# A change to a kernel

A Trainium2 kernel in raw Bass. Each change is traced through the code before it is run; then its result is given, and at the end why.

## The kernel

This version passes the check below. Parts that the changes do not touch are left out, as marked.

~~~python
import concourse.bass as bass
from concourse import mybir
from contextlib import ExitStack
def mixed_block_kernel(nc, x, ids, ctx_t, wqkv_t, wo_t, wr_t, wexp, ln1, ln2, ln2_col, decay, decay_row, bonus, w1_t, w2_t, out):
    F = mybir.dt.float32
    R = mybir.dt.float32r
    BF = mybir.dt.bfloat16
    I32 = mybir.dt.int32
    U32 = mybir.dt.uint32
    ALU = mybir.AluOpType
    ACT = mybir.ActivationFunctionType
    AX = mybir.AxisListType.X
    P = 128
    D = 256
    KC = D // P
    N = x.shape[0]
    NT = N // P
    B = 4
    S = N // B
    TB = S // P
# ... lines 21 to 23 left out
    NE = wexp.shape[0]
# ... lines 25 to 27 left out
    NSLOT = (2 * N + NE * (P - 1)) // P
    NSE = NSLOT + NSLOT % 2
# ... lines 30 to 35 left out
    with ctx:
# ... lines 37 to 51 left out
        ident_b = sb(base, "ident_b", [P, P], BF)
        earlier = sb(base, "earlier", [P, P], BF)
# ... lines 54 to 56 left out
        causal_t = sb(base, "causal_t", [P, 3 * P], BF)
# ... lines 58 to 72 left out
        w_row = sb(base, "w_row", [KC, P])
        t_row = sb(base, "t_row", [KC, KC, S])
# ... lines 75 to 175 left out
        xg = sb(scope_m, "xg", [P, NSLOT, D])
# ... lines 177 to 190 left out
        p_st = sb(scope_c, "p_st", [P, B, KC, S + 1])
        q_st = sb(scope_c, "q_st", [P, B, KC, S + 1])
# ... lines 193 to 206 left out
        bank = [ctx.enter_context(nc.psum_tensor(f"bank{i}", [P, 512], F)) for i in range(8)]
        qk_dram = nc.dram_tensor("qk_dram", (B, 2, 2, P, KC * S), F, kind="Internal").ap()
# ... lines 209 to 219 left out
        dve_chain = sem("dve_chain")
# ... lines 221 to 260 left out
        parts_out = [sem(f"parts_out{b}") for b in range(B)]
        pack_in = [sem(f"pack_in{b}") for b in range(B)]
# ... lines 263 to 269 left out
        nm_in = [sem(f"nm_in{b}") for b in range(B)]
# ... lines 271 to 305 left out
        m_yc = sem("m_yc")
# ... lines 307 to 311 left out
        wkv_row = sem("wkv_row")
        c_e = sem("c_e")
        c_f = sem("c_f")
        c_ev = sem("c_ev")
        c_pq = sem("c_pq")
# ... lines 317 to 335 left out
        NP = B * H // 2
        HP = H // 2
        LEAD = 12
        NM_AT = {(b + 1) * HP - LEAD + 1: b for b in range(1, B)}
# ... lines 340 to 358 left out
        KEY_BANK = [4, 5, 7, 3]
        EXP_BANK = [6, 2, 6, 2]
# ... lines 361 to 364 left out
        def keys_of(b):
            return bank[KEY_BANK[b]][:, :].rearrange("p (k t) -> p k t", k=KC)
        @block.sync
        def _(sp):
# ... lines 369 to 373 left out
            for dst, src in ((ln1_sb, ln1), (ln2_row, ln2.to_broadcast([P, D])), (ln2_sb, ln2_col), (decay_sb, decay), (w_row, decay_row), (bonus_sb, bonus)):
                sp.dma_start(dst[:, :], src).then_inc(in_small, 16)
# ... lines 376 to 431 left out
            for e in range(RING, NE):
                done = sp.value_load(incl_i[0:1, e - RING:e - RING + 1], min_val=0, max_val=NSLOT)
                sp.wait_ge(m_y, done + 1)
                load_expert(e)
            sp.wait_ge(y_out, 16 * NSLOT)
# ... lines 437 to 447 left out
        def _(pool):
# ... lines 449 to 467 left out
            g.memset(ident_b[:, :], 0.0)
            g.memset(causal[:, :], 0.0)
            g.memset(causal_t[:, :], 0.0)
# ... lines 471 to 486 left out
            link(g.iota(t_row[:, :, :], pattern=[[0, KC], [1, S]], base=0, channel_multiplier=0,
                        allow_small_or_imprecise_dtypes=True))
            g.affine_select(out=t_row[:, :, :], in_=t_row[:, :, :], compare_op=ALU.not_equal, fill=0.0,
                            base=-1, pattern=[[1, KC], [0, S]], channel_multiplier=1)
            g.affine_select(out=ident_b[:, :], in_=ident_b[:, :], compare_op=ALU.not_equal, fill=1.0,
# ... lines 492 to 494 left out
            for c in (0, 2):
                g.affine_select(out=causal_t[:, c * P:(c + 1) * P], in_=causal_t[:, c * P:(c + 1) * P],
# ... lines 497 to 528 left out
                link(g.tensor_scalar(hi, lo.bitcast(F), 1.0, 0.0, ALU.mult, ALU.add))
                g.tensor_tensor(lo, lo.bitcast(F), hi.bitcast(F), ALU.subtract).then_inc(split_done, 1)
            for m in range(NP + HP):
                bt = ep_batch(m, EP_WO)
                if bt is not None:
                    tiles = slice(bt * TB, (bt + 1) * TB)
                    pool.wait_ge(stats_in[2], TB * (bt + 1))
                    link(g.tensor_scalar(rs_tmp[:, 2, tiles, 1], rs_tmp[:, 2, tiles, 1], EPS, 1.0, ALU.add, ALU.mult))
                    g.tensor_tensor(rs[:, 2, tiles], rs_tmp[:, 2, tiles, 1], neghalf[:, :], ALU.pow).then_inc(rstd_in[2], 1)
            def add_half(n):
                i, cols = n // 2, slice(n % 2 * P, (n % 2 + 1) * P)
                if i < NT:
                    g.tensor_tensor(x_sb[:, i, cols], x_sb[:, i, cols], res[:, i, cols], ALU.add).then_inc(x12_in, 1)
            pool.wait_ge(route_tok, 1)
            for u in range(2):
                pool.wait_ge(xn_out[u], 16 * (NT // 2))
            pool.wait_ge(stats_in[2], NT)
            for s in range(NSLOT):
                if s >= GATHERS:
                    pool.wait_ge(xg_in[s % GATHERS], 16 * (s // GATHERS))
                    add_half(s - GATHERS)
                g.indirect_dma_start(xg[:, s, :], None, xn_dram,
                                     bass.IndirectOffsetOnAxis(slot_tok[:, s:s + 1], 0))\
                    .then_inc(xg_in[s % GATHERS], 16)
            for e in range(RING, NE):
                split_expert(e)
            for s in range(NSLOT):
                pool.wait_ge(m_yc, s + 1)
                g.indirect_dma_start(y_dram, bass.IndirectOffsetOnAxis(y_row[:, s:s + 1], 0), xg[:, s, :], None)\
                    .then_inc(y_out, 16)
            def c_scale(i):
                last = rsqrt(3, i)
                link(last)
                last = g.tensor_scalar(rs_tmp[:, 3, i, 1:2], mv[:, 3, i, 0:1], rs[:, 3, i:i + 1], -1.0,
                                       ALU.mult, ALU.mult)
                last.then_inc(rstd_in[3], 1)
            def c_times_v(b):
                pool.wait_ge(c_e, b + 1)
                e = e_now[:, b % 2, :, :]
                link(g.tensor_scalar(e, e, E_MAX, 0.0, ALU.min, ALU.max))
                if b >= 2:
                    pool.wait_ge(c_ytr, TB * (b - 1))
                g.tensor_tensor(e_v[:, b % 2, :, :], e, values_of(b), ALU.mult).then_inc(c_ev, 1)
            def d_round_h(i):
                pool.wait_ge(d_inv_h, i + 1)
                h = q_h[:, i % H_BUF, :]
                g.tensor_tensor(q_deq[:, i, 0:1], q_unit[:, i, 0:1], wmean[:, 0:1], ALU.mult).then_inc(d_deq_h, 1)
                g.tensor_scalar(h, h, q_inv[:, i, 0:1], MAGIC, ALU.mult, ALU.add).then_inc(d_hr, 1)
            def d_round_g(i):
                pool.wait_ge(d_inv_g, i + 1)
                g.tensor_scalar(q_g[:, i % 3, :], q_g[:, i % 3, :], q_inv[:, i, 1:2], MAGIC,
                                ALU.mult, ALU.add).then_inc(d_gr, 1)
# ... lines 581 to 587 stand in the diff
            c_times_v(2)
            for i in range(2):
                rsqrt(4, i).then_inc(rstd_in[4], 1)
            c_times_v(3)
            for i in range(2, 5):
                rsqrt(4, i).then_inc(rstd_in[4], 1)
            for i in range(H_AHEAD):
                d_round_h(i)
                rsqrt(4, i + 5).then_inc(rstd_in[4], 1)
            for i in range(NT):
                d_round_g(i)
                if i + H_AHEAD < NT:
                    d_round_h(i + H_AHEAD)
        @block.scalar
        def _(act):
            a = nc.scalar
            act.wait_ge(in_ctx, 16)
            for k in range(KC):
                a.activation(ctx_hi[:, k, :], ctx_sb[:, k, :], ACT.Copy).then_inc(ctx_hi_in, 1)
            def a_first(i):
                act.wait_ge(a_tr, i + 1)
                if i >= 2:
                    act.wait_ge(a_up, 2 * (i - 1))
                a.activation(a_hi[:, i % 2, :, :].rearrange("p k n -> p (k n)"), bank[4][:, 0:D],
                             ACT.Copy).then_inc(a_hi_in, 1)
            def a_share(i):
                act.wait_ge(a_up, 2 * i + 1)
                if i >= 2:
                    act.wait_ge(a_act_in, i - 1)
                a.activation(a_u[:, i % 2, :], bank[0][:, 0:D], ACT.Copy, scale=emask[:, 0, i:i + 1]).then_inc(a_u0, 1)
            def a_shares2(i):
                act.wait_ge(a_down, 2 * i + 1)
                if i >= 2:
                    act.wait_ge(a_x, i - 1)
                for e in range(2):
                    last = a.activation(a_y[:, i % 2, e, :], bank[2][:, e * D:(e + 1) * D], ACT.Copy,
                                        scale=emask[:, e, i:i + 1])
                last.then_inc(a_y01, 1)
            def b_turned(i):
                act.wait_ge(b_tr, i + 1)
                a.activation(h_t[:, :, i * P:(i + 1) * P], bank[6][:, 0:D].rearrange("p (k n) -> p k n", k=KC),
                             ACT.Copy).then_inc(b_ht, 1)
            def b_high(m):
                b, qk = m // 2, m % 2
                act.wait_ge(b_qk, m + 1)
                if b >= 1:
                    act.wait_ge(parts_out[b - 1], 32)
                a.activation(qk_parts[:, qk, 0, :, :], bank[7][:, :].rearrange("p (k n) -> p k n", k=KC),
                             ACT.Copy, scale=(HD ** -0.5 if qk == 0 else 1.0)).then_inc(b_hi, 1)
            a_first(0)
            a_first(1)
            act.wait_ge(emask_in, 1)
# ... lines 640 to 679 left out
            for m in range(NP + HP):
                b, hp = m // HP, m % HP
                if m < NP:
                    for n in (2 * m, 2 * m + 1):
# ... lines 684 to 686 left out
                        a.activation(E_sb[:, n % E_RING, :], bank[4 + n % 2][:, 0:3 * P], ACT.Exp).then_inc(exp_done, 1)
                if m in NM_AT:
                    nm_copy(NM_AT[m])
                if m in P_AT:
                    b_high(P_AT[m])
                bt = ep_batch(m, EP_HT)
                if bt is not None:
                    act.wait_ge(ep_ht, bt + 1)
                    a.activation(ho_t[:, :, :, :].rearrange("p t k n -> p (t k n)"), bank[EP_Z][:, :], ACT.Copy)\
                        .then_inc(ep_htc, 1)
                if m == 0:
                    v_copy(0)
                if hp == V_AT and b + 1 < B:
                    v_copy(b + 1)
                gidx = quad_at(m)
                if gidx is not None:
                    act.wait_ge(av_done, 4 * (gidx + 1))
                    if gidx >= 4:
                        act.wait_ge(ep_ot, gidx // 4)
                    a.activation(o_t[:, gidx % 4, :], bank[6][:, 0:S], ACT.Copy).then_inc(o_copied, 1)
            act.wait_ge(gate_d, 1)
            a.activation(gate[:, 1, :], gate[:, 0, :], ACT.Exp).then_inc(gate_e, 1)
            def m_xhigh(s):
                act.wait_ge(m_tr, s + 1)
                if s >= 2:
                    act.wait_ge(m_u, s - 1)
                a.activation(xg_hi[:, s % 2, :, :].rearrange("p k n -> p (k n)"), bank[0][:, 0:D],
                             ACT.Copy).then_inc(m_xhi, 1)
            def m_silu(s):
                act.wait_ge(m_g, s + 1)
                a.activation(sil[:, s % 2, :], bank[1 + s % 2][:, :], ACT.Silu).then_inc(m_sil, 1)
            def m_ahigh(s):
                act.wait_ge(m_at, s + 1)
                a.activation(act_hi[:, s % 2, :, :].rearrange("p k n -> p (k n)"), bank[5][:, :],
                             ACT.Copy).then_inc(m_ahi, 1)
            def m_result(s):
                act.wait_ge(m_y, s + 2)
                a.activation(xg[:, s, :], bank[6 + s % 2][:, 0:D], ACT.Copy).then_inc(m_yc, 1)
            m_xhigh(0)
            m_xhigh(1)
            m_silu(0)
            for s in range(NSLOT):
                if s + 1 < NSLOT:
                    m_silu(s + 1)
                m_ahigh(s)
                if s + 2 < NSLOT:
                    m_xhigh(s + 2)
                m_result(s)
            a.preload_act_table_set("natural_log_exp_and_others")
            a.activation(w_exp[:, :], w_neg[:, :], ACT.Exp).then_inc(c_first, 1)
            a.activation(p_st[:, :, :, 0:1], ctx_sb[:, :, :].rearrange("p k (b t) -> p b k t", b=B)[:, :, :, 0:1],
                         ACT.Copy, scale=Q_FIRST).then_inc(c_first, 1)
            a.activation(q_st[:, :, :, 0:1], ctx_sb[:, :, :].rearrange("p k (b t) -> p b k t", b=B)[:, :, :, 0:1],
                         ACT.Copy, scale=0.0, bias=Q_FIRST).then_inc(c_first, 1)
# ... lines 741 to 753 stand in the diff
                    act.wait_ge(stats_in[4], i - 1)
                a.activation(c_rec[:, i % 2, :], bank[i % 2][:, D:2 * D], ACT.Ln).then_inc(c_ln, 1)
                act.wait_ge(c_ln, i + 1)
                a.activation(c_rec[:, i % 2, :], c_rec[:, i % 2, :], ACT.Exp, scale=-1.0).then_inc(c_guess, 1)
            def c_norm(i):
                act.wait_ge(rstd_in[3], i + 1)
                if i >= 2:
                    act.wait_ge(c_tr, i - 1)
                a.activation(hc[:, i % 2, :], x_sb[:, i, :], ACT.Identity, scale=rs[:, 3, i:i + 1],
                             bias=rs_tmp[:, 3, i, 1:2]).then_inc(c_h, 1)
            for i in range(2):
                c_norm(i)
            c_exp(0)
            for i in range(2, 4):
                c_norm(i)
            c_exp(1)
            c_norm(4)
# ... lines 771 to 781 stand in the diff
            a.preload_act_table(ACT.Gelu)
            def d_h_copy(i):
                act.wait_ge(d_htr, i + 1)
                if i >= 2:
                    act.wait_ge(d_up, 2 * (i - 1))
                a.activation(q_ht[:, i % 2, :, :].rearrange("p k n -> p (k n)"), bank[6][:, 0:D],
                             ACT.Copy, bias=-MAGIC).then_inc(d_htc, 1)
            def d_gelu_of(i):
                act.wait_ge(d_deq_h, i + 1)
                if i >= 3:
                    act.wait_ge(d_gtr, i - 2)
                for c in range(2):
                    act.wait_ge(d_up, 2 * i + c + 1)
                    a.activation(q_g[:, i % 3, c * 512:(c + 1) * 512], bank[2 + c][:, :], ACT.Gelu,
                                 scale=q_deq[:, i, 0:1]).then_inc(d_gelu, 1)
            def d_g_copy(i):
                act.wait_ge(d_gtr, i + 1)
                if i >= 2:
                    act.wait_ge(d_down, i - 1)
                for c in range(2):
                    last = a.activation(q_gt[:, i % 2, 4 * c:4 * c + 4, :].rearrange("p k n -> p (k n)"),
                                        bank[4 + c][:, :], ACT.Copy, bias=-MAGIC)
                last.then_inc(d_gtc, 1)
            d_h_copy(0)
            for step in range(NT + 2):
                if step < NT:
                    d_gelu_of(step)
                if step + 1 < NT:
                    d_h_copy(step + 1)
                if step >= 2:
                    d_g_copy(step - 2)
        @block.vector
        def _(dve):
            v = nc.vector
            chain = [0]
            def link(ins):
                chain[0] += 1
                ins.then_inc(dve_chain, 1)
                dve.wait_ge(dve_chain, chain[0])
            def stats(kind, i, src):
                link(v.bn_stats(stat6[:, i % 2, :], src))
                v.bn_aggr(mv[:, kind, i, :], stat6[:, i % 2, :]).then_inc(stats_in[kind], 1)
            def normalise(dst, kind, i, src, factor=None):
                return v.tensor_scalar(dst, src, mv[:, kind, i, 0:1],
                                       rs[:, kind, i:i + 1] if factor is None else factor,
                                       ALU.subtract, ALU.mult)
            def a_norm(i):
                dve.wait_ge(rstd_in[0], i + 1)
                if i >= 2:
                    dve.wait_ge(a_tr, i - 1)
                normalise(a_h[:, i % 2, :], 0, i, x_sb[:, i, :]).then_inc(a_h_in, 1)
            dve.wait_ge(in_x[0], 16)
# ... lines 834 to 853 left out
            v.tensor_scalar(w_row[:, :], w_row[:, :], -1.0, 0.0, ALU.mult, ALU.min).then_inc(wkv_row, 1)
# ... lines 855 to 905 left out
            def quantise(step):
                j = step // 3
                raw, dst = ((w1_raw, w1q), (w2_raw, w2q))[j]
# ... lines 909 to 912 left out
                else:
                    last = v.tensor_scalar(dst[:, :, :].rearrange("p k n -> p (k n)"), raw, MAGIC, None, ALU.subtract)
# ... lines 915 to 1040 left out
            for m in range(NP + HP):
                for at, piece in ((EP_BASE, ep_scale), (EP_OT, ep_norm), (EP_WO, ep_top), (EP_WO, ep_add),
                                  (EP_RMS, ep_rms)):
                    bt = ep_batch(m, at)
                    if bt is not None and (bt < B - 1 or at < EP_WO or piece is ep_top):
# ... lines 1046 to 1056 left out
            dve.wait_ge(ep_lgc, B)
# ... lines 1058 to 1083 left out
            ep_add(B - 1)
            for c in range(2):
                if c == 1:
                    ep_rms(B - 1)
# ... lines 1088 to 1098 left out
            link(v.tensor_tensor(cmp_s[:, :, :], iota_s[:, :, :], incl[:, :].unsqueeze(1).to_broadcast([P, NSE, NE]),
                                 ALU.is_ge))
            link(v.tensor_reduce(slot_ef[:, :], cmp_s[:, :, :], AX, ALU.add))
            v.tensor_copy(incl_i[:, :], incl[:, :])
            v.tensor_scalar(slot_e[:, :], slot_ef[:, :], float(NE - 1), 1.0, ALU.min, ALU.add)
            link(v.tensor_scalar(ring_f[:, :], slot_ef[:, :], float(NE - 1), None, ALU.min))
            for e in range(RING, NE, RING):
                link(v.tensor_scalar(wrap_f[:, :], slot_ef[:, :], float(e), float(RING), ALU.is_ge, ALU.mult))
                link(v.tensor_tensor(ring_f[:, :], ring_f[:, :], wrap_f[:, :], ALU.subtract))
            v.tensor_scalar(slot_r[:, :], ring_f[:, :], float(WE), None, ALU.mult).then_inc(route_pos, 1)
            dve.wait_ge(gate_e, 1)
            link(v.tensor_scalar(gate[:, 0, :], gate[:, 1, :], 1.0, None, ALU.add))
            link(v.reciprocal(gate[:, 2, :], gate[:, 0, :]))
            v.tensor_tensor(gate[:, 3, :], gate[:, 1, :], gate[:, 2, :], ALU.mult)
            def m_xlow(s):
                dve.wait_ge(m_xhi, s + 1)
                v.tensor_tensor(xg_lo[:, s % 2, :, :].rearrange("p k n -> p (k n)"), bank[0][:, 0:D],
                                xg_hi[:, s % 2, :, :].rearrange("p k n -> p (k n)").bitcast(F), ALU.subtract)\
                    .then_inc(m_xlo, 1)
            def m_alow(s):
                dve.wait_ge(m_ahi, s + 1)
                v.tensor_tensor(act_lo[:, s % 2, :, :].rearrange("p k n -> p (k n)"), bank[5][:, :],
                                act_hi[:, s % 2, :, :].rearrange("p k n -> p (k n)").bitcast(F), ALU.subtract)\
                    .then_inc(m_alo, 1)
            def m_gate(s):
                dve.wait_ge(m_sil, s + 1)
                dve.wait_ge(m_u, s + 1)
                v.tensor_tensor(act_m[:, s % 2, :], sil[:, s % 2, :], bank[3 + s % 2][:, :], ALU.mult).then_inc(m_act, 1)
            for s in range(2):
                m_xlow(s)
            m_gate(0)
            for s in range(NSLOT):
                m_alow(s)
                if s + 1 < NSLOT:
                    m_gate(s + 1)
                if s + 2 < NSLOT:
                    m_xlow(s + 2)
            def c_combine(i):
                dve.wait_ge(yc_in[i % YB], 16 * (i // YB + 1))
                if i == 0:
                    dve.wait_ge(x12_in, 2 * NT)
                for c in range(2):
                    link(v.scalar_tensor_tensor(x_sb[:, i, :], yc[:, i % YB, c, :], gate[:, 2 + c, i:i + 1],
                                                x_sb[:, i, :], ALU.mult, ALU.add))
                link(v.bn_stats(stat6[:, i % 2, :], x_sb[:, i, :]))
                v.bn_aggr(mv[:, 3, i, :], stat6[:, i % 2, :]).then_inc(stats_in[3], 1)
            def c_scans(b):
                dve.wait_ge(c_f, b + 1)
                if b == 0:
                    dve.wait_ge(c_first, 3)
                f = bank[EXP_BANK[b]][:, :].rearrange("p (k t) -> p k t", k=KC)
                fv = keys_of(b)
# ... lines 1151 to 1156 stand in the diff
                                                fv[:, k, :], 0.0, ALU.mult, ALU.add)
                last.then_inc(c_pq, 1)
            def c_result(i):
                dve.wait_ge(c_guess, i + 1)
                r, low = c_rec[:, i % 2, :], c_low[:, i % 2, :]
                link(v.tensor_tensor(low, bank[i % 2][:, D:2 * D], r, ALU.mult))
                link(v.scalar_tensor_tensor(r, low, 2.0, r, ALU.subtract, ALU.mult))
                link(v.tensor_tensor(low, bank[i % 2][:, 0:D], r, ALU.mult))
                link(v.tensor_tensor(x_sb[:, i, :], x_sb[:, i, :], low, ALU.subtract))
                link(v.bn_stats(stat6[:, i % 2, :], x_sb[:, i, :]))
                v.bn_aggr(mv[:, 4, i, :], stat6[:, i % 2, :]).then_inc(stats_in[4], 1)
            def d_h_scales(i):
                dve.wait_ge(rstd_in[4], i + 1)
                if i >= H_BUF:
                    dve.wait_ge(d_htr, i - H_BUF + 1)
                h = q_h[:, i % H_BUF, :]
                link(normalise(h, 4, i, x_sb[:, i, :]))
                link(v.tensor_reduce(q_top[:, i, 0:1], h, AX, ALU.max, apply_absolute_value=True))
                link(v.tensor_scalar(q_unit[:, i, 0:1], q_top[:, i, 0:1], EPS, 1.0 / 127.0, ALU.max, ALU.mult))
                v.reciprocal(q_inv[:, i, 0:1], q_unit[:, i, 0:1]).then_inc(d_inv_h, 1)
            def d_g_scales(i):
                dve.wait_ge(d_gelu, 2 * (i + 1))
                link(v.tensor_reduce(q_top[:, i, 1:2], q_g[:, i % 3, :], AX, ALU.max, apply_absolute_value=True))
                link(v.tensor_scalar(q_unit[:, i, 1:2], q_top[:, i, 1:2], EPS, 1.0 / 127.0, ALU.max, ALU.mult))
                v.reciprocal(q_inv[:, i, 1:2], q_unit[:, i, 1:2]).then_inc(d_inv_g, 1)
            def d_last(i):
                dve.wait_ge(d_down, i + 1)
                dve.wait_ge(d_deq_g, i + 1)
                if i >= 2:
                    dve.wait_ge(out_done[i % 2], 16 * (i // 2))
                v.scalar_tensor_tensor(x_out[:, i % 2, :], bank[7 - i % 2 * 7][:, 0:D],
                                       q_deq[:, i, 1:2], x_sb[:, i, :], ALU.mult, ALU.add).then_inc(d_out, 1)
            for i in range(5):
                c_combine(i)
            c_scans(0)
            for i in range(5, 7):
                c_combine(i)
            c_scans(1)
            c_combine(7)
            for i in range(2):
                c_result(i)
            c_scans(2)
            for i in range(2, 4):
                c_result(i)
            c_scans(3)
            for i in range(4, NT):
                c_result(i)
                if i < 4 + H_AHEAD:
                    d_h_scales(i - 4)
            for i in range(NT + 2):
                if i < NT:
                    d_g_scales(i)
                if i + H_AHEAD < NT:
                    d_h_scales(i + H_AHEAD)
                if i >= 2:
                    d_last(i - 2)
# ... lines 1213 to 1218 stand in the diff
                return t_.matmul(dst, l_lo, r_hi, start=False, stop=stop)
            def transpose_d(dst, src, chunks=KC, idt=None):
                for k in range(chunks):
                    last = t_.transpose(dst[:, k * P:(k + 1) * P], src[:, k * P:(k + 1) * P],
                                        ident[:, :] if idt is None else idt)
                return last
            def a_product(i, c, hi, lo, dst):
                for k in range(KC):
                    last = mm3(dst, hi[:, i % 2, k, :], lo[:, i % 2, k, :],
                               ctx_hi[:, k, c * 512:(c + 1) * 512], ctx_lo[:, k, c * 512:(c + 1) * 512],
                               start=(k == 0), stop=(k == KC - 1))
                return last
            def a_first(i):
                pe.wait_ge(a_h_in, i + 1)
                if i == 0:
                    pe.wait_ge(consts, 1)
                if i >= 1:
                    pe.wait_ge(a_lo_in, i)
                transpose_d(bank[4], a_h[:, i % 2, :]).then_inc(a_tr, 1)
            def a_upper(i, c):
                pe.wait_ge(a_lo_in, i + 1)
                if i == 0:
                    pe.wait_ge(ctx_lo_in, KC)
                if i >= 1:
                    pe.wait_ge(a_u_in, i)
                a_product(i, c, a_hi, a_lo, bank[c][:, :]).then_inc(a_up, 1)
            def a_middle(i):
                pe.wait_ge(a_act_in, i + 1)
                if i >= 1:
                    pe.wait_ge(a_lo2_in, i)
                transpose_d(bank[5], a_act[:, i % 2, :]).then_inc(a_tr2, 1)
            def a_lower(i, c):
                pe.wait_ge(a_lo2_in, i + 1)
                if i >= 1:
                    pe.wait_ge(a_y01 if c == 0 else a_y_in, i)
                a_product(i, c, a_acthi, a_actlo, bank[2 + c][:, :]).then_inc(a_down, 1)
            def b_turn(i):
                pe.wait_ge(b_xn, i + 1)
                if i >= 1:
                    pe.wait_ge(b_ht, i)
                transpose_d(bank[6], xn_b[:, i % 2, :]).then_inc(b_tr, 1)
            def b_product(n):
                b, qk = n // 2, n % 2
                if n == 0:
                    pe.wait_ge(wqkv_scaled, 1)
                    pe.wait_ge(w_scale_in, 1)
                else:
                    pe.wait_ge(b_lo, n)
                pe.wait_ge(b_ht, TB * (b + 1))
                for m in range(KC):
                    for k in range(KC):
                        last = t_.matmul(bank[7][:, m * S:(m + 1) * S],
# ... lines 1271 to 1277 left out
            for i in range(NT):
# ... lines 1279 to 1289 left out
                if i == 2:
                    pe.wait_ge(w_abs_in, 1)
                    pe.wait_ge(consts, 2)
                    t_.matmul(bank[7][:, 0:2], ones_f[:, :], wabs[:, :], start=True, stop=True).then_inc(w_tot, 1)
# ... lines 1294 to 1296 left out
            def v_proj(b):
                for t in range(TB):
                    for k in range(KC):
                        last = t_.matmul(bank[EP_X][:, t * D:(t + 1) * D], h_t[:, k, b * S + t * P:b * S + (t + 1) * P],
                                         wqkv[:, k, 2 * D:3 * D], start=(k == 0), stop=(k == KC - 1))
                last.then_inc(b_v, 1)
            def max_rows(b):
# ... lines 1304 to 1306 left out
                elif b == 1:
                    pe.wait_ge(b_lo, 2 * B)
                else:
                    pe.wait_ge(ep_htc, b - 1)
                for t in range(TB):
                    last = t_.transpose(bank[EP_Z][0:H, t * P:(t + 1) * P], negmax[:, b % 2, t, :], ident[:, :])
# ... lines 1313 to 1316 left out
            def score_row_pair(r):
# ... lines 1318 to 1325 left out
                for t in range(TB):
                    for odd in range(2):
                        last = t_.matmul(row_banks(r)[odd][:, t * P:t * P + (t + 1) * P],
# ... lines 1329 to 1332 left out
            def score_col_pair(r):
                b, j, _ = heads_of(r)
# ... lines 1335 to 1342 left out
                for odd in range(2):
                    t_.matmul(bank[4 + odd][:, 0:3 * P], ident_b[:, :], causal_t[:, :], start=True, stop=False)
                for odd in range(2):
                    t_.matmul(bank[4 + odd][:, 0:S], k[parts[odd], j, 0:P], q[parts[odd], j, :], start=False, stop=False)
                for odd in range(2):
                    t_.matmul(bank[4 + odd][:, S:S + P], k[parts[odd], j, P:S], q[parts[odd], j, P:S],
                              start=False, stop=True).then_inc(st_done, 1)
            def weighted_values(g):
# ... lines 1351 to 1356 left out
                dst = bank[6]
                for half in range(TB):
                    for n in range(4 * g, 4 * g + 4):
# ... lines 1360 to 1362 left out
                        if half == 0:
                            t_.matmul(dst[r, 0:S], v_aug[:, b % 2, 0, h, :], E[:, 0:S], start=True, stop=False)
                        else:
                            t_.matmul(dst[r, P:S], v_aug[:, b % 2, 1, h, :], E[:, S:S + P], start=False, stop=True)\
                                .then_inc(av_done, 1)
            def ep_turn_o(bt):
                pe.wait_ge(o_copied, 4 * (bt + 1))
                pe.wait_ge(b_vaug, min(bt + 2, B))
# ... lines 1371 to 1373 left out
                for t in range(TB):
                    for gr in range(H // 4):
                        last = t_.transpose(bank[(EP_X, EP_Y)[t]][:, gr * P:(gr + 1) * P], o_t[:, gr, t * P:(t + 1) * P],
# ... lines 1377 to 1384 left out
            def ep_base(bt):
                pe.wait_ge(nm_row, min(bt + 2, B))
                if bt >= 1:
                    pe.wait_ge(ep_htc, bt)
                for t in range(TB):
                    for k in range(KC):
                        last = t_.matmul(bank[EP_Z][:, t * NE:(t + 1) * NE],
# ... lines 1392 to 1394 left out
            def ep_logits(bt):
                pe.wait_ge(ep_htc, bt + 1)
                for t in range(TB):
                    for k in range(KC):
                        last = t_.matmul(bank[EP_Y][:, t * NE:(t + 1) * NE], ho_t[:, t, k, :], wc[:, k, :],
                                         start=(k == 0), stop=(k == KC - 1))
                last.then_inc(ep_lg, 1)
            def ep_out(bt, t):
                for k in range(KC):
                    last = t_.matmul(bank[EP_X][:, t * D:(t + 1) * D], ho_t[:, t, k, :], wo[:, k, :],
                                     start=(k == 0), stop=(k == KC - 1))
                last.then_inc(ep_wo, 1)
            def turn_wo():
                pe.wait_ge(a_lo_in, NT)
                for m in range(KC):
                    for k in range(KC):
                        last = t_.transpose(bank[4][:, (m * KC + k) * P:(m * KC + k + 1) * P],
                                            wo[:, k, m * P:(m + 1) * P], ident[:, :])
                last.then_inc(wo_tr, 1)
            def join_weights():
# ... lines 1415 to 1417 left out
                for k in range(KC):
                    for m in range(KC):
                        last = t_.matmul(bank[5][:, k * NE:(k + 1) * NE], wo_turned(m, k), wr[:, m, :],
# ... lines 1421 to 1436 left out
            for m in range(NP + HP):
# ... lines 1438 to 1449 left out
                if bt is not None:
                    ep_out(bt, 0)
                    if bt < B - 1:
# ... lines 1453 to 1456 left out
                if hp == V_AT and b + 1 < B:
# ... lines 1458 to 1468 left out
            t_.matmul(bank[1][:, 0:(NT + 1) * NE], earlier[:, :], flat, start=True, stop=False)
            for i in range(NT):
                reps = NT - i
                last = t_.matmul(bank[1][:, (i + 1) * NE:(NT + 1) * NE].rearrange("p (i e) -> p i e", i=reps),
# ... lines 1473 to 1475 left out
            ep_out(B - 1, 1)
            for n in range(2 * NT):
# ... lines 1478 to 1480 left out
                last = t_.matmul(bank[2][:, 0:NSE], slot_oh[:, c, i, :], slot_val[:, c, i, :],
# ... lines 1482 to 1485 left out
                if s >= 1:
                    pe.wait_ge(m_xlo, s)
                transpose_d(bank[0], xg[:, s, :]).then_inc(m_tr, 1)
            def place_of(s):
                return pe.value_load(slot_r[0:1, s:s + 1], min_val=0, max_val=(RING - 1) * WE)
            def splits_of(s):
                return pe.value_load(slot_e[0:1, s:s + 1], min_val=1, max_val=NE)
            def m_up(s, c, r):
                u = s % 2
                for k in range(KC):
                    w = (k * 2 + c) * INTER
                    last = mm3(bank[1 + 2 * c + u][:, :], xg_hi[:, u, k, :], xg_lo[:, u, k, :],
                               we_hi[:, bass.ds(r + w, INTER)], we_lo[:, bass.ds(r + w, INTER)],
                               start=(k == 0), stop=(k == KC - 1))
                last.then_inc(m_g if c == 0 else m_u, 1)
            def m_down(s, r):
                u = s % 2
                pe.wait_ge(m_alo, s + 1)
                if s >= 2:
                    pe.wait_ge(m_yc, s - 1)
                for j in range(IC):
                    w = 2 * KC * INTER + j * D
                    last = mm3(bank[6 + u][:, 0:D], act_hi[:, u, j, :], act_lo[:, u, j, :],
                               we_hi[:, bass.ds(r + w, D)], we_lo[:, bass.ds(r + w, D)],
                               start=(j == 0), stop=(j == IC - 1))
                last.then_inc(m_y, 1)
            pe.wait_ge(route_pos, 1)
            pe.sem_inc(m_y, 1)
            r_now, r_next = place_of(0), place_of(1)
            splits = splits_of(0)
            m_transpose(0)
            m_transpose(1)
            pe.wait_ge(split_done, splits)
            pe.wait_ge(m_xlo, 1)
            m_up(0, 0, r_now)
            m_up(0, 1, r_now)
            splits = splits_of(1)
            for s in range(NSLOT):
                if s + 1 < NSLOT:
                    pe.wait_ge(split_done, splits)
                    pe.wait_ge(m_xlo, s + 2)
                    m_up(s + 1, 0, r_next)
                pe.wait_ge(m_act, s + 1)
                transpose_d(bank[5], act_m[:, s % 2, :], chunks=IC).then_inc(m_at, 1)
                if s + 1 < NSLOT:
                    m_up(s + 1, 1, r_next)
                if s + 2 < NSLOT:
                    m_transpose(s + 2)
                    r_after = place_of(s + 2)
                    splits = splits_of(s + 2)
                m_down(s, r_now)
                if s + 2 < NSLOT:
# ... lines 1538 to 1550 stand in the diff
                                     start=False, stop=(tt == TB - 1 and k == KC - 1))
                last.then_inc(c_tr, 1)
            def c_result(i):
                b, tt = i // TB, i % TB
                if tt == 0:
                    pe.wait_ge(c_pq, b + 1)
                    pe.wait_ge(c_ev, b + 1)
                if i >= 2:
                    pe.wait_ge(stats_in[4], i - 1)
                cols = slice(tt * P, (tt + 1) * P)
                for j, (st, now) in enumerate(((q_st, e_now), (p_st, e_v))):
                    for k in range(KC):
                        dst = bank[i % 2][:, (1 - j) * D + k * P:(1 - j) * D + (k + 1) * P]
                        t_.matmul(dst, st[:, b, k, cols], ident[:, :], start=True, stop=False)
                        last = t_.matmul(dst, now[:, b % 2, k, cols], ident[:, :], start=False, stop=True)
                last.then_inc(c_ytr, 1)
            def d_h_turn(i):
                pe.wait_ge(d_hr, i + 1)
                if i >= 1:
                    pe.wait_ge(d_htc, i)
                transpose_d(bank[6], q_h[:, i % H_BUF, :]).then_inc(d_htr, 1)
            def d_up_products(i):
                pe.wait_ge(d_htc, i + 1)
                for c in range(2):
                    if i >= 1:
                        pe.wait_ge(d_gelu, 2 * (i - 1) + c + 1)
                    for k in range(KC):
                        last = t_.matmul(bank[2 + c][:, :], q_ht[:, i % 2, k, :], w1q[:, k, c * 512:(c + 1) * 512],
                                         start=(k == 0), stop=(k == KC - 1))
                    last.then_inc(d_up, 1)
            def d_g_turn(i):
                pe.wait_ge(d_gr, i + 1)
                if i >= 1:
                    pe.wait_ge(d_gtc, i)
                for c in range(2):
                    last = transpose_d(bank[4 + c], q_g[:, i % 3, c * 512:(c + 1) * 512], chunks=FC // 2)
                last.then_inc(d_gtr, 1)
            def d_down_products(i):
                pe.wait_ge(d_gtc, i + 1)
                if i >= 2:
                    pe.wait_ge(d_out, i - 1)
                elif i == 1:
                    pe.wait_ge(stats_in[4], NT - 1)
                for j in range(FC):
# ... lines 1595 to 1608 stand in the diff
            for i in range(6, NT):
                c_result(i)
            d_h_turn(0)
            d_up_products(0)
            for step in range(NT + 3):
                if 2 <= step < NT + 2:
                    d_g_turn(step - 2)
                if step + 1 < NT:
                    d_h_turn(step + 1)
                if step >= 3:
                    d_down_products(step - 3)
                if step + 1 < NT:
                    d_up_products(step + 1)
def kernel(**inputs):
    import numpy as np
    import concourse.bacc as bacc
    from concourse.bass_utils import run_bass_kernel_spmd
    def arr(name):
        return np.asarray(inputs[name])
    P, D = 128, 256
    x = arr("x")
    wg, wu, wd = arr("L0_ffn_Wg"), arr("L0_ffn_Wu"), arr("L0_ffn_Wd")
    NE, INTER = wg.shape[0], wg.shape[1]
    up = np.stack([wg.transpose(0, 2, 1), wu.transpose(0, 2, 1)], axis=2).reshape(NE, D // P, P, 2 * INTER)
    up = up.transpose(0, 2, 1, 3).reshape(NE, P, -1)
    down = wd.transpose(0, 2, 1).reshape(NE, INTER // P, P, D).transpose(0, 2, 1, 3).reshape(NE, P, -1)
    heads, hd = 16, 16
    chunk, part = np.divmod(np.arange(D), P)
    odd_dim, jj = np.divmod(part, heads // 4)
    odd, dim = np.divmod(odd_dim, hd)
    spread = (2 * (jj * (D // P) + chunk) + odd) * hd + dim
    col = lambda a: a.reshape(D // P, P).T
    w1, w2 = arr("L1_ffn_w1"), arr("L1_ffn_w2")
    laid = {
        "x": x.reshape(-1, D),
        "ids": arr("itok_BxS_13_99985").reshape(-1, P).T,
        "ctx_t": arr("ctx_2048").transpose(2, 0, 1),
        "wqkv_t": np.concatenate([arr("L0_ffn_Wq").T[:, spread], arr("L0_ffn_Wk").T[:, spread], arr("L0_ffn_Wv").T], axis=1),
        "wo_t": arr("L0_ffn_Wo").T,
        "wr_t": arr("L0_ffn_Wr").T,
        "wexp": np.concatenate([up, down], axis=2),
        "ln1": col(arr("L0_ffn_w_ln1")),
        "ln2": arr("L0_ffn_w_ln2").reshape(1, -1),
        "ln2_col": col(arr("L0_ffn_w_ln2")),
        "decay": col(arr("L1_xattn_w")),
        "decay_row": arr("L1_xattn_w").reshape(D // P, P),
        "bonus": col(arr("L1_xattn_u")),
        "w1_t": w1.T.reshape(D // P, P, w1.shape[0]),
        "w2_t": w2.T.reshape(w2.shape[1] // P, P, D),
    }
    nc = bacc.Bacc("TRN2", target_bir_lowering=False, num_devices=1, dynamic_dma_scratch_size=8192)
    arrays, args = {}, []
# ... lines 1661 to 1668 left out
~~~

## The check

Each version is built for the chip and then run in the instruction-level simulator with its race detector on. The run must end, and the outputs must be finite and agree with the reference within bounds. A version can fail by a data race, a semaphore race, a deadlock, NaN or inf, wrong values, a read of memory that it has not written, or a refusal by the build. The simulator fills memory that was never written with NaN and refuses most reads of bytes that still belong to an earlier tile.

## Change 1, to the kernel above

~~~diff
--- before.py
+++ after.py
@@ -581,7 +581,7 @@
                 g.tensor_tensor(q_deq[:, i, 1:2], q_unit[:, i, 1:2], wmean[:, 1:2], ALU.mult).then_inc(d_deq_g, 1)
             for i in range(NT):
                 c_scale(i)
-                if i == 4:
+                if i == 3:
                     c_times_v(0)
                 if i == 5:
                     c_times_v(1)
@@ -741,13 +741,13 @@
             def c_exp(b):
                 act.wait_ge(c_tr, TB * (b + 1))
                 if b >= 2:
+                    act.wait_ge(c_pq, b - 1)
+                a.activation(bank[EXP_BANK[b]][:, :], bank[KEY_BANK[b]][:, :], ACT.Exp).then_inc(c_f, 1)
+                if b >= 2:
                     act.wait_ge(c_ytr, TB * (b - 1))
                 for k in range(KC):
                     last = a.activation(e_now[:, b % 2, k, :], keys_of(b)[:, k, :], ACT.Exp, bias=e_bias[:, k:k + 1])
                 last.then_inc(c_e, 1)
-                if b >= 2:
-                    act.wait_ge(c_pq, b - 1)
-                a.activation(bank[EXP_BANK[b]][:, :], bank[KEY_BANK[b]][:, :], ACT.Exp).then_inc(c_f, 1)
             def c_divide(i):
                 act.wait_ge(c_ytr, i + 1)
                 if i >= 2:
@@ -771,11 +771,11 @@
             c_divide(0)
             c_norm(5)
             c_divide(1)
-            for i in range(6, 8):
-                c_norm(i)
+            c_norm(6)
             c_exp(2)
-            for i in range(2, 4):
-                c_divide(i)
+            c_divide(2)
+            c_norm(7)
+            c_divide(3)
             c_exp(3)
             for i in range(4, NT):
                 c_divide(i)
@@ -1151,6 +1151,7 @@
                 for k in range(KC):
                     last = v.tensor_tensor_scan(q_st[:, b, k, 1:S + 1], w_exp[:, k:k + 1].to_broadcast([P, S]),
                                                 f[:, k, :], Q_FIRST, ALU.mult, ALU.add)
+                dve.wait_ge(c_e, b + 1)
                 link(v.tensor_tensor(fv, f, values_of(b), ALU.mult))
                 for k in range(KC):
                     last = v.tensor_tensor_scan(p_st[:, b, k, 1:S + 1], w_exp[:, k:k + 1].to_broadcast([P, S]),
@@ -1213,6 +1214,9 @@
         @block.tensor
         def _(pe):
             t_ = nc.tensor
+            def keep_awake(n, dst):
+                for _ in range(n):
+                    t_.matmul(dst[:, 0:3 * P], ident_b[:, :], causal_t[:, :], start=True, stop=True)
             def mm3(dst, l_hi, l_lo, r_hi, r_lo, start, stop):
                 t_.matmul(dst, l_hi, r_hi, start=start, stop=False)
                 t_.matmul(dst, l_hi, r_lo, start=False, stop=False)
@@ -1538,13 +1542,15 @@
                     r_now, r_next = r_next, r_after
                 else:
                     r_now = r_next
+            pe.wait_ge(m_yc, NSLOT - 1)
+            pe.wait_ge(wkv_row, 1)
+            for b in range(B):
+                t_.matmul(keys_of(b), w_row[:, :], t_row[:, :, :], start=True, stop=False)
+            keep_awake(28, bank[1])
             pe.wait_ge(m_yc, NSLOT)
-            pe.wait_ge(wkv_row, 1)
             def c_keys(i):
                 b, tt = i // TB, i % TB
                 dst = keys_of(b)
-                if tt == 0:
-                    t_.matmul(dst, w_row[:, :], t_row[:, :, :], start=True, stop=False)
                 pe.wait_ge(c_h, i + 1)
                 for k in range(KC):
                     last = t_.matmul(dst[:, k, tt * P:(tt + 1) * P], hc[:, i % 2, k * P:(k + 1) * P], ident[:, :],
@@ -1595,14 +1601,15 @@
                     last = t_.matmul(bank[7 - i % 2 * 7][:, 0:D], q_gt[:, i % 2, j, :], w2q[:, j, :],
                                      start=(j == 0), stop=(j == FC - 1))
                 last.then_inc(d_down, 1)
-            for i in range(5):
+            for i in range(4):
                 c_keys(i)
-            c_result(0)
-            c_keys(5)
-            c_result(1)
-            for i in range(6, NT):
+            for i in range(2):
+                c_result(i)
+            for i in range(4, 7):
                 c_keys(i)
-            for i in range(2, 6):
+            c_result(2)
+            c_keys(7)
+            for i in range(3, 6):
                 c_result(i)
             pe.wait_ge(w_quant, 1)
             pe.wait_ge(c_pq, B)
~~~

### Trace

1. The diff, hunk by hunk.
- Pool: `c_times_v(0)` moves from after `c_scale(4)` to after `c_scale(3)`. It touches c_e, c_ev, e_now and e_v.
- ACT `c_exp`: the full-bank Exp into `EXP_BANK[b]` (c_f), with its c_pq wait, now precedes the e_now pair (c_e) and its c_ytr wait.
- ACT order becomes norm6, exp2, div2, norm7, div3, exp3.
- DVE `c_scans`: adds `dve.wait_ge(c_e, b + 1)` before the write of fv.
- PE: adds `keep_awake`, which writes a bank's columns 0:384 from ident_b and causal_t.
- PE: after m_yc >= NSLOT-1 and wkv_row, four w_row x t_row matmuls go to banks 4, 5, 7, 3. Then come 28 dummies to bank 1, then the m_yc >= NSLOT wait. The start matmul leaves `c_keys`.
- PE order: keys 0-3, results 0-1, keys 4-6, result 2, key 7, results 3-5.

2. Sizes. `D = 256` and `KC = 2`. The keys view fills 512 columns as KC x S, so S = 256, TB = 2, N = 1024 and NT = 8. NSLOT = (2048 + 127*NE)//128, which is 15 + NE for NE from 1 to 128. For an even NE, NSLOT is odd: NE = 8 gives 3064//128 = 23. `NSE = NSLOT + NSLOT % 2` pads such an odd count. The value of NE is not printed.

3. Are banks 4, 5, 7, 3 free when the early matmuls write them? Take NSLOT = 23, last slot 22, u = 0.
- Bank 7 holds slot 21's down product. ACT `m_result(21)` reads it and raises m_yc to 22 = NSLOT-1, the awaited value. Slot 22's result lies in bank 6, which is untouched.
- Banks 3 and 4 hold the up products of slots 22 and 21, read by DVE `m_gate`. Before its last bank 5 transpose, PE ran `pe.wait_ge(m_act, s + 1)` with s = 22, so both reads are finished.
- Bank 5 is read by `m_ahigh(22)` and `m_alow(22)`. The latter waits on m_ahi, and `m_down(22)` waited on m_alo >= 23.

All four are released. With an odd NE the last slot would be odd and its y would sit in bank 7, so this rests on parity. Eight or another even number of experts fits the padding of NSE, but the printed lines do not prove it.

4. Is bank 1 free for `keep_awake`? Its last reader is `m_silu(22)` on bank 1. `m_gate(22)` waits on m_sil >= 23 and raises m_act to 23, which PE has seen. The next user is `c_result(1)` on the same PE queue; matmuls complete in program order, and each of its column groups begins with `start=True`. Nothing reads the dummy values.

5. Operands of `keep_awake`: ident_b is [128,128] bf16 and causal_t is [128,384] bf16, both in `base`. The output is 384 fp32 columns, within one bank. The same pair is already used in `score_col_pair`. w_row keeps its wkv_row wait, and t_row is read later than PE's consts waits, as before. The full initialiser list and the end of `base` are left out, but w_row and ident in the same phase come from comparable allocations.

6. Does moving the start matmul break accumulation? The Trainium skill's page on PSUM says a `first_mm` matmul clears bits only in its own bank over the written quadrants. The four starts hit four different banks and set all 512 columns. Until `c_keys`, PE writes only bank 1. During `c_keys`, PE also writes banks 0 and 1 through `c_result`. No start=True touches 4, 5, 7 or 3 again before their keys are complete, so `start=False` adds onto the decay term.

7. `c_exp` now raises c_f before ACT reads the key bank for e_now, while DVE overwrites that bank as fv. Can fv land first? For b = 0, DVE passes c_f >= 1 and scans bank 6 into q_st while ACT reads bank 4, a different bank. Then `dve.wait_ge(c_e, b + 1)` holds the write of bank 4. c_e is raised on the k = 1 activation, and k = 0 precedes it on ACT's strict FIFO. For b = 3, DVE reads bank 2 and ACT reads bank 3. The added wait closes this.

8. Reuse of the Exp banks. b = 2 writes bank 6 after c_pq >= 1, so scans(0) is over. b = 3 writes bank 2 after c_pq >= 2. b = 0 writes bank 6, last read by ACT's own `m_result(22)`, whose PE write was awaited through m_y. e_now slot 0 is rewritten at b = 2 after c_ytr >= 2, when results 0 and 1 have read it; Pool's accesses precede those through c_ev. During exp(2) and exp(3), DVE works at most on the preceding batch, in different banks.

9. Who relied on the old c_e/c_f order? Pool waits on c_e itself. PE enters the d phase after `pe.wait_ge(c_pq, B)`; DVE's c_pq = 4 now follows c_e >= 4, so the last read of bank 3 is covered before `d_up_products` writes it.

10. Does the new order deadlock?
- norm0, norm1, keys 0-1, exp0 (c_tr 2), norm2, norm3, keys 2-3, exp1 (c_tr 4).
- Pool `c_times_v(0)` after scale 3 needs c_e >= 1. exp0 needs only norms 0-1, so no cycle forms. scale 4 follows, and DVE combined 0-4 before scans(0).
- PE results 0-1 need c_pq >= 1 and c_ev >= 1, both available. norm4 needs c_tr >= 3; keys4 follows. div0 needs c_ytr 1; norm5 needs c_tr 4; div1 follows.
- norm6 needs rstd 7. Pool's times_v(1) before it needs c_e 2, which is there; combine 6 precedes scans(1). c_tr >= 5 comes from keys4.

11. Middle and end.
- exp2 needs c_tr 6 (key 5), c_pq 1 and c_ytr 2: met.
- Result 2 needs c_pq 2, c_ev 2 and stats_in[4] >= 1. DVE result0 follows scans(1) and combine7 and needs only div0.
- div2 needs c_ytr 3, which result 2 gives without key 7. norm7 then lets key 7 run.
- div3 needs c_ytr 4. Result 3 stands after key 7, which norm7 has already fed, and needs stats_in[4] >= 2 from DVE result1.
- exp3 needs c_tr 8, c_pq 2 and c_ytr 4. scans(2) has c_f 3 and c_e 3. Results 4-5 need c_pq 3, c_ev 3, stats 3 and 4. scans(3) gets c_e 4, and PE's c_pq >= 4 is reached.

Every wait has a producer that does not stand behind it.

12. hc slots: norm(i) waits c_tr >= i-1, so key i-2 has read hc[i%2]; norm7 waits for 6. c_rec slots: div3 waits stats_in[4] >= 2. Neither guard changed.

13. Weighing. The values are the same sums, with the decay term still first. The riskiest new access is the early write of bank 7 while the last expert result is pending. `pe.wait_ge(m_yc, NSLOT - 1)` closes it when NSLOT is odd. The early c_f is closed by the added c_e wait. The expected result is a pass, with the remaining doubt on slot parity and on lines left out.

Verdict before the run: it passes the check (chance of passing: 90 in 100).

### Result

The version passed the check. It also gave the right result on a Trainium2 chip.

## Why change 1 passed

A near version failed with a data race:

~~~text
PsumBankConflict: PSUM bank conflict (core 0): DVE WRITE(bank4) and the earlier Activation READ(bank4) both use PSUM bank 4, partitions 0-31, and nothing orders them: the earlier instruction is Activation instruction #261 and engine DVE is only synchronized with Activation instructions through #259.
Prior Instruction I-1446 : ACT Activation out=[dt.float32@e_now_set+256:[[1024, 128], [1, 256]]] in=[dt.float32@bank4_set+256:[[512, 128], [1, 256]], dt.float32@e_bias_set+1:[[2, 128], [1, 1]], 1, 0] func=ActivationFunctionType.Exp  update:S[c_e]++1
[cut]
~~~

From that version to this one:

~~~diff
--- before.py
+++ after.py
@@ -1152,4 +1152,5 @@
                     last = v.tensor_tensor_scan(q_st[:, b, k, 1:S + 1], w_exp[:, k:k + 1].to_broadcast([P, S]),
                                                 f[:, k, :], Q_FIRST, ALU.mult, ALU.add)
+                dve.wait_ge(c_e, b + 1)
                 link(v.tensor_tensor(fv, f, values_of(b), ALU.mult))
                 for k in range(KC):
~~~

`c_exp` now raises c_f before ACT reads the key bank for e_now. DVE scans the Exp result after `dve.wait_ge(c_f, b + 1)`, then overwrites the key bank with fv. For b = 0 these are bank 6 (Exp result) and bank 4 (keys). Only `dve.wait_ge(c_e, b + 1)` now holds that overwrite. c_e is raised by the k = 1 activation, and ACT is strict FIFO, so the k = 0 read is covered too.

The near version differs by exactly that line. Its message names a DVE write and an ACT read of bank 4. The reader is the Exp with `e_bias_set+1`, writing `e_now_set+256` and updating c_e: the k = 1 half, Activation #261. DVE was synchronised only through #259, likely the c_f activation, with the k = 0 half between. In the old order c_e came before c_f, so the c_f wait alone protected both reads.

The deciding rule, stated by the message and by the Trainium skill's page on PSUM, is that two engines' accesses to one bank and the same partitions must be ordered. The early decay matmuls are the other exposed place: m_act, m_alo and `pe.wait_ge(m_yc, NSLOT - 1)` release banks 3, 4, 5 and 7, the last when NSLOT is odd.

The trace in hindsight. Step 7 decided it, naming the added c_e wait and the fv overwrite that the near run shows racing. One statement is false. Step 8 says "DVE works at most on the preceding batch": once c_f reaches 3, `c_scans(2)` may scan bank 6 while ACT is still reading bank 7 in `c_exp(2)`, and likewise banks 2 and 3 for batch 3. The different banks and the c_e wait keep this safe, so the finding stands. Step 3's odd NSLOT rested on an unprinted NE. With an even NSLOT, nothing printed would order the bank 7 start matmul after the last `m_result`, so the clean race check makes an odd count likely. Step 5's closing on `base` also leaned on left-out lines; the pass shows no fault there.

To carry over. When a producer's signal is moved ahead of its other reads of a PSUM bank, check every consumer that reads or overwrites that bank after the earlier signal, and find the wait that covers the last of the delayed reads.
